# A change to a kernel

A Trainium2 kernel in raw Bass. Each change is traced through the code before it is run; then its result is given, and at the end why.

## The inputs

From the reference program:

~~~python
kernel_name = 'mk_perceiver_d2_seqx_r4_5ff850'
~~~

The reference program's inputs, by name, type and shape:

~~~text
x: float32 [64, 32, 256]
ctx_1024: float32 [64, 257, 256]
mask_BxSxS2_ik1: int32 [64, 32, 257]
L0_xattn_wq: float32 [256, 256]
L0_xattn_wk: float32 [256, 256]
L0_xattn_wv: float32 [256, 256]
L0_xattn_w_out: float32 [256, 256]
L0_attn_W1: float32 [256, 1536]
L0_attn_b1: float32 [1536]
L0_attn_W2: float32 [512, 256]
L0_attn_b2: float32 [256]
L0_attn_init_h: float32 [512]
L0_ffn_Wg: float32 [256, 8]
L0_ffn_W1: float32 [8, 256, 1024]
L0_ffn_b1: float32 [8, 1024]
L0_ffn_W2: float32 [8, 1024, 256]
L0_ffn_b2: float32 [8, 256]
L0_ffn_Ws1: float32 [256, 1024]
L0_ffn_bs1: float32 [1024]
L0_ffn_Ws2: float32 [1024, 256]
L0_ffn_bs2: float32 [256]
L1_xattn_wq: float32 [256, 256]
L1_xattn_bq: float32 [256]
L1_xattn_wk: float32 [256, 256]
L1_xattn_bk: float32 [256]
L1_xattn_wv: float32 [256, 256]
L1_xattn_bv: float32 [256]
L1_attn_Wq: float32 [256, 256]
L1_attn_bq: float32 [256]
L1_attn_Wk: float32 [256, 256]
L1_attn_bk: float32 [256]
L1_attn_Wv: float32 [256, 256]
L1_attn_bv: float32 [256]
L1_ffn_gate_w: float32 [16, 256]
L1_ffn_gate_bias: float32 [16]
L1_ffn_w1: float32 [16, 192, 256]
L1_ffn_w2: float32 [16, 256, 192]
L1_ffn_w3: float32 [16, 192, 256]
L1_ffn_ws1: float32 [192, 256]
L1_ffn_ws2: float32 [256, 192]
L1_ffn_ws3: float32 [192, 256]
~~~

## The kernel

This version passes the check below. Parts that the changes do not touch are left out, as marked.

~~~python
from contextlib import ExitStack
import numpy as np
import concourse.bass as bass
from concourse import mybir
F32 = mybir.dt.float32
BF16 = mybir.dt.bfloat16
F16 = mybir.dt.float16
I32 = mybir.dt.int32
U32 = mybir.dt.uint32
ALU = mybir.AluOpType
ACT = mybir.ActivationFunctionType
AX = mybir.AxisListType
P = 128
B, S, D = 64, 32, 256
SK = 257
T = B * S
# ... lines 17 to 19 left out
NT = T // P
# ... lines 21 to 25 left out
E1, I1, K1 = 16, 192, 4
# ... lines 27 to 33 left out
class Count:
    def __init__(self, sem, credit=0, unit=1):
        self.sem, self.credit, self.unit, self.base = sem, credit, unit, 0
    def at(self, n):
        return (n + self.credit + self.base) * self.unit
    def next(self):
        self.base += 1
        return self.at(0)
class Core:
    def __init__(self, nc, ctx, dram):
        self.nc, self.ctx, self.dram = nc, ctx, dram
        self.counts = []
    def sb(self, name, shape, dt=F32, ctx=None):
        if ctx is not None:
            name = f"{self.stage}_{name}"
        return (ctx or self.ctx).enter_context(self.nc.sbuf_tensor(name, shape, dt))
    def count(self, name, credit=0, unit=1):
        self.counts.append(Count(self.ctx.enter_context(self.nc.semaphore(name)), credit, unit))
        return self.counts[-1]
def group(g):
# ... lines 54 to 60 stand in the diff
    g = np.arange(16)[None, :]
    parts = {
        "ident": p == c,
        "pair": p // HD % 2 == np.arange(2 * S)[None, :] // S,
        "repeat": p % S == np.arange(2 * S)[None, :] % S,
        "causal": np.where((p // S == c // S) & (c <= p), 0.0, MASKED),
# ... lines 67 to 73 stand in the diff
def start(k):
    nc, d = k.nc, k.dram
    with nc.Block() as block:
        @block.sync
        def _(sp):
            for g in range(G):
                sp.dma_start(k.x[:, tiles_of(g), :], d["x"][g * TG:(g + 1) * TG, :].rearrange("(t p) d -> p t d", p=P)).then_inc(k.x_loaded[g].sem, 16)
        @block.scalar
        def _(act):
            act.dma_start(k.consts[:, :], d["consts"]).then_inc(k.consts_loaded.sem, 16)
        @block.gpsimd
        def _(pool):
            for s in k.counts:
                if s.credit:
                    pool.sem_inc(s.sem, s.credit * s.unit)
        @block.vector
        def _(dve):
            dve.memset(k.ones_row[:, :], 1.0)
            dve.memset(k.ones_h[:, :], 1.0)
            dve.memset(k.eps[:, :], EPS / NS ** 2)
# ... lines 94 to 104 left out
        self.fetch, self.prepare, self.rows, self.units = fetch, prepare, rows, units
def boundary(k, b):
    nc, ps = k.nc, k.ps
    H = NT // 2
    PB, TB = 0, 2
    k.entered += 1
    e = k.entered
    with ExitStack() as ctx, nc.Block() as block:
# ... lines 113 to 117 left out
        raw = [k.sb(f"raw_{n}", [P, k.dram[n].shape[0] // P, k.dram[n].shape[1]], ctx=ctx) for n in b.split]
# ... lines 119 to 129 left out
        def _(sp):
            for n, t in zip(b.split, raw):
                sp.dma_start(t[:, :, :], k.dram[n].rearrange("(c p) n -> p c n", p=P)).then_inc(k.split_loaded.sem, 16)
            for n in b.plain:
                sp.dma_start(k.w[n][:, :, :], k.dram[n].rearrange("(c p) n -> p c n", p=P)).then_inc(k.plain_loaded.sem, 16)
            if b.fetch:
                b.fetch(sp)
            if b.rows:
                for t in range(NT):
                    sp.wait_ge(k.l_low.sem, k.l_low.at(t + 1))
                    sp.dma_start(k.n_rows[t * P:(t + 1) * P, :], row[t % 4][:, :, :].rearrange("p x d -> p (x d)")).then_inc(k.l_rows[t % 4].sem, 16)
                for q in range(4):
                    sp.wait_ge(k.l_rows[q].sem, k.l_rows[q].at(NT // 4))
            sp.wait_ge(k.plain_loaded.sem, k.plain_loaded.at(len(b.plain)))
# ... lines 144 to 180 left out
                act.activation(k.ident_h[:, :], k.c["ident"], ACT.Copy).then_inc(k.ident_ready.sem, 1)
# ... lines 182 to 278 left out
    k.first = False
# ... lines 280 to 285 left out
        last = pe.matmul(k.ps[:, 4 + u % 4, :], w[:, c, m * P:(m + 1) * P], x[:, c, group(g)], start=(n == 0), stop=(n == len(products) - 1))
# ... lines 287 to 304 left out
def heads_attention(k, stage):
    nc, ps, c_ = k.nc, k.ps, k.c
# ... lines 307 to 327 left out
    with ExitStack() as ctx:
# ... lines 329 to 343 left out
        KB, VB, TB, OB, SB = 0, 1, 2, 3, 4
        wk, wv = k.w["L0_xattn_wk_t"], k.w["L0_xattn_wv_t"]
        pair = c_["pair"]
        def after(i, p, n):
            return i + (p + n) // 2, (p + n) % 2
        with nc.Block() as block:
            @block.sync
            def _(sp):
                def fetch(i, p):
                    b = 2 * i + p
                    sp.wait_ge(k.a_centred.sem, k.a_centred.at(b - 1))
                    sp.dma_start(ctx_t[p][:, :, :], k.dram["ctx_t"][bass.ds(b, 1), :, :].rearrange("o (c p) n -> p (o c) n", p=P)).then_inc(k.a_ctx[p].sem, 16)
                    sp.wait_ge(k.a_maskb.sem, k.a_maskb.at(b - 1))
                    for r in range(4):
                        sp.dma_start(mask_i[p][r * S:(r + 1) * S, :], k.dram["mask"][bass.ds(b, 1), :, :].rearrange("o s n -> (o s) n")).then_inc(k.a_mask[p].sem, 16)
                with sp.Fori(0, B // 2) as i:
                    fetch(i, 0)
                    fetch(i, 1)
            @block.tensor
            def _(pe):
# ... lines 364 to 385 left out
                def scores(i, p):
# ... lines 387 to 389 left out
                    for c in range(C):
                        for r in range(4):
                            rows = slice(r * S, (r + 1) * S)
# ... lines 393 to 395 left out
                    for c in range(C):
                        for r in range(4):
                            rows = slice(r * S, (r + 1) * S)
# ... lines 399 to 588 left out
    nc, ps = k.nc, k.ps
    N = 2
# ... lines 591 to 635 left out
            def _(act):
                act.activation(g_init[:, 0, :], init[:, 0, :], ACT.Sigmoid).then_inc(k.r_init.sem, 1)
                act.wait_ge(k.r_init.sem, 2)
                for u in range(G * J):
                    j, p = u % J, u % N
                    act.wait_ge(k.r_proj.sem, k.r_proj.at(u + 1))
                    if u >= N:
                        act.wait_ge(k.r_scan.sem, k.r_scan.at(u - N + 1))
                    for part in (1, 2, 0):
                        act.activation(sig[p][:, part, :], ps[:, 3 * (u % 2) + part, :], ACT.Sigmoid, scale=1 / (WS * NS), bias=bias1[:, 0, part * J + j:part * J + j + 1])
                    act.activation(val[p][:, :], ps[:, 3 * (u % 2), :], ACT.Identity, scale=1 / (WS * NS), bias=bias_half[:, j:j + 1]).then_inc(k.r_sig.sem, 1)
# ... lines 647 to 692 left out
            def _(pool):
                for t in range(NT):
                    pool.tensor_tensor(k.x[:, t, :], k.x[:, t, :], bias2[:, 0, :], ALU.add).then_inc(k.r_biased.sem, 1)
def top8(k, dve, values, v8, i8, i8f):
    for t in range(NT):
        last = dve.max(v8[:, t, :], values[:, t, :])
# ... lines 699 to 701 left out
        last = dve.max_index(i8[:, t, :], v8[:, t, :], values[:, t, :])
# ... lines 703 to 706 left out
class Mixture:
    def __init__(self, n, experts, chosen, blocks, width, shared_weight):
        self.n, self.E, self.K, self.blocks, self.width, self.shared_weight = n, experts, chosen, blocks, width, shared_weight
        self.tiles = T * chosen // P + experts - 1
# ... lines 711 to 725 stand in the diff
    E, K, NTL = mix.E, mix.K, mix.tiles
    LB, PB, SB = 7, 6, 5
    with ExitStack() as ctx, nc.Block() as block:
        hot = k.sb("hot", [P, K, E, NT], ctx=ctx)
# ... lines 730 to 735 left out
        need_i = k.sb("need_i", [P, E], I32, ctx=ctx)
        need = k.sb("need", [P, E], ctx=ctx)
        ones_e = k.sb("ones_e", [P, E], ctx=ctx)
# ... lines 739 to 744 stand in the diff
        hi_f = k.sb("hi_f", [P, K, NT], ctx=ctx)
# ... lines 746 to 753 stand in the diff
        def _(pe):
            for t in range(NT):
                products = [(w, x, c) for w, x in three(wg, (k.n_h, k.n_l)) for c in range(C)]
                for n, (w, x, c) in enumerate(products):
                    last = pe.matmul(ps[:, LB, t * E:(t + 1) * E], x[:, c, t * P:(t + 1) * P], w[:, c, :], start=(n == 0), stop=(n == len(products) - 1))
            last.then_inc(k.m_logits.sem, 1)
# ... lines 760 to 775 stand in the diff
        @block.sync
        def _(sp):
            first = mix.E * mix.blocks
            for q in range(mix.blocks):
                sp.wait_ge(k.t_wlow.sem, k.t_wlow.at(max(q - 1, 0)))
                sp.dma_start(raw[q % 2][:, :], k.dram[f"m{mix.n}_w"][first + q, :, :]).then_inc(k.t_raw[q % 2].sem, 16)
        @block.gpsimd
        def _(pool):
            first = mix.E * mix.blocks
            for q in range(mix.blocks):
                pool.wait_ge(k.t_raw[q % 2].sem, k.t_raw[q % 2].at(q // 2 + 1))
                pool.tensor_scalar(wh[:, first + q, :], raw[q % 2][:, :], WS, 1.0, ALU.mult, ALU.mult)
                pool.tensor_scalar(raw[q % 2][:, :], raw[q % 2][:, :], WS, 1.0, ALU.mult, ALU.mult).then_inc(k.t_cast.sem, 1)
                pool.wait_ge(k.t_cast.sem, k.t_cast.at(q + 1))
                pool.tensor_tensor(wl[:, first + q, :], raw[q % 2][:, :], wh[:, first + q, :], ALU.subtract).then_inc(k.t_wlow.sem, 1)
        @block.vector
        def _(dve):
# ... lines 793 to 796 left out
            dve.tensor_copy(iota_h[:, :], c_["iota"])
            choose(dve)
            iota = c_["iota"][:, 0:E].unsqueeze(2).broadcast_to([P, E, NT])
# ... lines 800 to 805 left out
            for kk in range(2, K):
                dve.tensor_tensor(tmp[:, :, :], tmp[:, :, :], hot[:, kk, :, :], ALU.add).then_inc(k.m_chain.sem, 1)
# ... lines 808 to 815 left out
            dve.tensor_scalar(need_i[:, :], upto[:, :, NT - 1], float(P - 1), None, ALU.add).then_inc(k.m_chain.sem, 1)
            dve.tensor_tensor(tmp[:, :, :], upto[:, :, :], total[:, :, :], ALU.subtract)
            dve.wait_ge(k.m_chain.sem, k.m_chain.next())
            dve.tensor_scalar(need_i[:, :], need_i[:, :], 7, None, ALU.arith_shift_right).then_inc(k.m_chain.sem, 1)
# ... lines 820 to 825 left out
            tile = c_["iota"][:, 0:NTL].unsqueeze(2).broadcast_to([P, NTL, E])
# ... lines 827 to 830 left out
            dve.scalar_tensor_tensor(place[:, :, :], begins[:, :].unsqueeze(2).broadcast_to([P, E, NT]), float(P), place[:, :, :], ALU.mult, ALU.add).then_inc(k.m_chain.sem, 1)
            dve.wait_ge(k.m_chain.sem, k.m_chain.next())
            dve.tensor_scalar(exp_f[:, 0:NTL], exp_f[:, 0:NTL], float(E - 1), None, ALU.min).then_inc(k.m_chain.sem, 1)
            dve.wait_ge(k.m_chain.sem, k.m_chain.next())
            for j in range(AT_ONCE - 2, -1, -1):
                digits = exp_f[:, AT_ONCE - 1:AT_ONCE - 1 + NTL] if j == AT_ONCE - 2 else packed[:, :]
                dve.scalar_tensor_tensor(packed[:, :], digits, float(E1), exp_f[:, j:j + NTL], ALU.mult, ALU.add).then_inc(k.m_chain.sem, 1)
                dve.wait_ge(k.m_chain.sem, k.m_chain.next())
            dve.tensor_copy(r.expert[:, :], packed[:, :])
            for kk in range(K):
                dve.tensor_tensor(hot[:, kk, :, :], hot[:, kk, :, :], place[:, :, :], ALU.mult).then_inc(k.m_chain.sem, 1)
                dve.wait_ge(k.m_chain.sem, k.m_chain.next())
# ... lines 843 to 864 stand in the diff
        s.base += n
def experts_of(k, eng, mix, r, s, n):
    packed = eng.value_load(r.expert[0:1, s:s + 1], min_val=0, max_val=E1 ** AT_ONCE - 1)
    return [k.nc.snap((packed >> 4 * j) & (E1 - 1), engines=[eng.engine], min_val=0, max_val=mix.E - 1) for j in range(n)]
class Experts:
    def __init__(self, k, eng, mix, r, tiles):
        self.k, self.eng, self.mix, self.r, self.tiles = k, eng, mix, r, tiles
# ... lines 872 to 882 left out
def first_tiles(k, mix, wh, wl, b1, r=None):
    nc, ps = k.nc, k.ps
    shared = r is None
    N = NT if shared else mix.tiles
    F = mix.feeds
    HALF, PER = F0 // 2, FC // 2
    UB, YB, XB = 0, 4, 6
    with ExitStack() as ctx, nc.Block() as block:
# ... lines 891 to 893 left out
        if shared:
            raw = [k.sb(f"raw{p}", [P, mix.width], ctx=ctx) for p in range(2)]
        else:
            y = [k.sb(f"{name}_y{p}", [P, D], ctx=ctx) for p in range(2)]
            rows = [k.sb(f"rows{b}", [P, 2 * D], F16, ctx=ctx) for b in range(4)]
# ... lines 899 to 904 left out
        def _(pe):
            experts = Experts(k, pe, mix, r, N)
            def turn(s):
                pe.wait_ge(k.t_rows[s % 4].sem, k.t_rows[s % 4].at(s // 4 + 1))
# ... lines 909 to 955 left out
        def _(act):
# ... lines 957 to 968 left out
            def cast(q):
                act.wait_ge(k.t_raw[q % 2].sem, k.t_raw[q % 2].at(q // 2 + 1))
                act.activation(wh[:, q, :], raw[q % 2][:, :], ACT.Copy, scale=WS).then_inc(k.t_cast.sem, 1)
            silu(0)
            silu(1)
            for s in range(N):
                if s + 2 < N:
                    silu(s + 2)
                if shared:
                    for q in range(s * F, (s + 1) * F):
# ... lines 979 to 985 stand in the diff
            def take(s):
                dve.wait_ge(k.t_trans.sem, k.t_trans.at(s + 1))
                dve.wait_ge(k.t_up.sem, k.t_up.at(2 * (s - 1)))
                dve.tensor_copy(x_s[s % 2][:, :, :, :].rearrange("p x c n -> p (x c n)"), ps[:, XB + s % 2, 0:D].bitcast(F16)).then_inc(k.t_xcopied.sem, 1)
            def split(s):
                dve.wait_ge(k.t_down.sem, k.t_down.at(s - 1))
                for n in range(2):
# ... lines 993 to 997 left out
                    dve.scalar_tensor_tensor(low, h, HS, high, ALU.mult, ALU.subtract).then_inc(k.t_low.sem, 1)
            def add(s):
                dve.wait_ge(k.t_down.sem, k.t_down.at(s + 1))
                dve.scalar_tensor_tensor(k.x[:, s, :], ps[:, YB + s % 2, 0:D], mix.shared_weight / (WS * HS), k.x[:, s, :], ALU.mult, ALU.add).then_inc(k.t_ycopied.sem, 1)
            def cast_low(q):
                dve.wait_ge(k.t_cast.sem, k.t_cast.at(q + 1))
                dve.scalar_tensor_tensor(wl[:, q, :], raw[q % 2][:, :], WS, wh[:, q, :], ALU.mult, ALU.subtract).then_inc(k.t_wlow.sem, 1)
# ... lines 1005 to 1010 left out
            for s in range(N):
# ... lines 1012 to 1015 left out
                if shared:
                    add(s)
                    for q in range(s * F, (s + 1) * F):
# ... lines 1019 to 1041 stand in the diff
        s.base += 2 * N
    if shared:
        for s in (k.t_cast, k.t_wlow):
            s.base += N * F
# ... lines 1046 to 1054 left out
def second_tiles(k, mix, wh, wl, r):
    nc, ps = k.nc, k.ps
    N = NT + mix.tiles
    R = 8
# ... lines 1059 to 1061 left out
    with ExitStack() as ctx, nc.Block() as block:
        h32 = [k.sb(f"h{b}", [P, 2, P], ctx=ctx) for b in range(4)]
        hs = [k.sb(f"hs{b}", [P, 3, P], F16, ctx=ctx) for b in range(4)]
        raw = [k.sb(f"raw{b}", [P, mix.width], ctx=ctx) for b in range(4)]
        y = [k.sb(f"y{b}", [P, D], ctx=ctx) for b in range(4)]
        rows = [k.sb(f"rows{b}", [P, 2 * D], F16, ctx=ctx) for b in range(R)]
# ... lines 1068 to 1075 left out
        def _(pe):
            shared, routed = Experts(k, pe, mix, None, NT), Experts(k, pe, mix, r, mix.tiles)
            def expert(u):
                return shared.of(u) if u < NT else routed.of(u - NT)
            def turn(u):
                s = u - NT
                pe.wait_ge(k.t_rows[s % R].sem, k.t_rows[s % R].at(s // R + 1))
# ... lines 1083 to 1086 left out
                last.then_inc(k.t_trans.sem, 1)
# ... lines 1088 to 1100 left out
            def descend(u, j):
                e, out, h = expert(u), ps[:, YB + u % 2, 0:D], hs[u % 4]
                if j == 0:
# ... lines 1104 to 1106 left out
                    else:
                        pe.wait_ge(k.t_ycopied.sem, k.t_ycopied.at(u - NT - 1))
# ... lines 1109 to 1127 left out
        def _(act):
            def take(u):
                s = u - NT
                act.wait_ge(k.t_trans.sem, k.t_trans.at(s + 1))
                act.wait_ge(k.t_up.sem, k.t_up.at(u - 3))
                act.activation(x_s[u % 4][:, :, :, :].rearrange("p x c n -> p (x c n)"), ps[:, XB + s % 2, 0:D].bitcast(F16), ACT.Copy).then_inc(k.t_xcopied.sem, 1)
# ... lines 1134 to 1137 left out
            def cast(e):
                act.wait_ge(k.t_raw[e % 4].sem, k.t_raw[e % 4].at(e // 4 + 1))
                act.activation(wh[:, e, :], raw[e % 4][:, :], ACT.Copy, scale=WS).then_inc(k.t_cast.sem, 1)
# ... lines 1141 to 1147 stand in the diff
            for u in range(N):
                if NT <= u + 3 < N:
                    take(u + 3)
# ... lines 1151 to 1157 left out
        def _(dve):
            def gate(u):
# ... lines 1160 to 1169 left out
                dve.tensor_tensor(z[REST:P, 2, :], h[0:REST, 1, :], z[0:REST, 2, :], ALU.subtract).then_inc(k.t_low.sem, 1)
# ... lines 1171 to 1173 left out
            def cast_low(e):
                dve.wait_ge(k.t_cast.sem, k.t_cast.at(e + 1))
                dve.scalar_tensor_tensor(wl[:, e, :], raw[e % 4][:, :], WS, wh[:, e, :], ALU.mult, ALU.subtract).then_inc(k.t_wlow.sem, 1)
# ... lines 1177 to 1184 left out
                    cast_low(e)
        @block.sync
        def _(sp):
# ... lines 1188 to 1203 stand in the diff
    for s in (k.t_cast, k.t_wlow):
        s.base += mix.E
    for s in (k.t_trans, k.t_xcopied, k.t_ycopied):
        s.base += mix.tiles
    for b in range(4):
        k.t_raw[b].base += mix.E // 4
# ... lines 1210 to 1216 stand in the diff
    with ExitStack() as ctx, nc.Block() as block:
        y = [k.sb(f"c_y{p}", [P, K, D], ctx=ctx) for p in range(4)]
        if biases is not None:
# ... lines 1220 to 1235 stand in the diff
                pe.wait_ge(k.m_cw.sem, k.m_cw.at(1))
                for t in range(NT):
                    last = pe.transpose(ps[0:E + 1, t // 4, (t % 4) * P:(t % 4 + 1) * P], cw[:, t, :], c_["ident"])
                last.then_inc(k.m_cwt.sem, 1)
                pe.wait_ge(k.g_weights.sem, k.g_weights.at(1))
                for s in range(NT // 2):
                    pe.wait_ge(k.g_based.sem, k.g_based.at(s - 3))
                    for t in (2 * s, 2 * s + 1):
                        last = pe.matmul(ps[:, CB + s % 4, t % 2 * D:(t % 2 + 1) * D], cw_t[:, t * P:(t + 1) * P], biases[:, :], start=True, stop=True)
                    last.then_inc(k.g_biased.sem, 1)
        @block.vector
        def _(dve):
            if biases is not None:
                dve.memset(cw[:, :, E:E + 1], mix.shared_weight)
                for n in range(K):
                    last = dve.tensor_tensor(hot[:, n, :, :], c_["iota"][:, 0:E].unsqueeze(1).broadcast_to([P, NT, E]), r.choice[:, :, n:n + 1].broadcast_to([P, NT, E]), ALU.is_equal)
                last.then_inc(k.m_chain.sem, 1)
                dve.wait_ge(k.m_chain.sem, k.m_chain.next())
                for n in range(K):
                    last = dve.tensor_tensor(hot[:, n, :, :], hot[:, n, :, :], r.w[:, n, :].unsqueeze(2).broadcast_to([P, NT, E]), ALU.mult)
                last.then_inc(k.m_chain.sem, 1)
                dve.wait_ge(k.m_chain.sem, k.m_chain.next())
# ... lines 1258 to 1283 stand in the diff
    return octets[:, bass.ds(q * size + 2 * lo, 2 * n)].bitcast(F16)
def stage_first_mixture_and_attentions(k):
    nc, ps = k.nc, k.ps
    mix = MIX0
# ... lines 1288 to 1292 left out
        boundary(k, Boundary(weights, rows=True))
# ... lines 1294 to 1299 left out
def route_first(k, mix, wh, wl, r, b1, b2):
    nc, ps = k.nc, k.ps
    with ExitStack() as ctx:
# ... lines 1303 to 1310 left out
        def choose(dve):
# ... lines 1312 to 1315 left out
            dve.tensor_tensor(ex[:, :, :], v8[:, :, :], v8[:, :, 0:1].broadcast_to([P, NT, 8]), ALU.subtract).then_inc(k.m_shift.sem, 1)
# ... lines 1317 to 1328 left out
            def _(sp):
                sp.dma_start(b1[:, :], k.dram["m0_b1"]).then_inc(k.m_bias.sem, 16)
                sp.dma_start(b2[:, :], k.dram["m0_b2"]).then_inc(k.m_bias.sem, 16)
                sp.wait_ge(k.m_bias.sem, 32)
        route(k, mix, k.w["L0_ffn_Wg"], wh, wl, scores, choose, r)
class Ring:
# ... lines 1335 to 1338 left out
        self.rows = k.sb("b_ctx", [P, self.SLOTS, QB, 2, D], ctx=ctx)
        self.last = k.sb("b_ctx_last", [QB, self.SLOTS, D], ctx=ctx)
# ... lines 1341 to 1343 left out
    def fetch_rows(self, eng, n):
        k, a = self.k, n % self.SLOTS
        rows = k.dram["ctx"][n * QB:(n + 1) * QB, :, :]
# ... lines 1347 to 1349 left out
QB = 4
# ... lines 1351 to 1368 left out
def single_attention(k, stage, qp_t, ring, combine_with):
    nc, ps, c_ = k.nc, k.ps, k.c
# ... lines 1371 to 1409 left out
    with ExitStack() as ctx:
# ... lines 1411 to 1419 left out
        SB, TB, OB, FB = 0, 3, 5, 7
# ... lines 1421 to 1424 left out
            def _(sp):
                for n in range(A, NQ):
                    sp.wait_ge(k.b_scored.sem, k.b_scored.at(n - A + 1))
                    ring.fetch_turned(sp, n)
                    sp.wait_ge(k.b_out.sem, k.b_out.at(n - A + 1))
                    ring.fetch_rows(sp, n)
            @block.gpsimd
            def _(pool):
                for t in range(NT):
                    pool.tensor_tensor(k.x[:, t, :], k.x[:, t, :], k.w["L1_xattn_bv"][:, 0, :], ALU.add)
# ... lines 1435 to 1452 left out
                    pe.transpose(ps[0:QB, TB + p, 2 * P:3 * P], pn_l[p][:, :], c_["ident"]).then_inc(k.b_trans.sem, 1)
# ... lines 1454 to 1482 left out
            def _(act):
                def exponential(n):
                    act.wait_ge(k.b_max.sem, k.b_max.at(n + 1))
                    act.wait_ge(k.b_normed.sem, k.b_normed.at(n - 2))
                    act.activation(probs[n % 3][:, :], ps[:, SB + n % 3, 0:SK], ACT.Exp, bias=neg_max[:, n:n + 1], accum_out=sums[:, n:n + 1]).then_inc(k.b_exp.sem, 1)
                def outputs(n):
                    act.wait_ge(k.b_out.sem, k.b_out.at(n + 1))
                    act.wait_ge(k.b_oturned.sem, k.b_oturned.at(n - 1))
                    act.activation(o_s[n % 2][:, :], ps[:, OB + n % 2, 0:D], ACT.Copy).then_inc(k.b_ocopied.sem, 1)
                def outputs_turned(n):
                    act.wait_ge(k.b_oturned.sem, k.b_oturned.at(n + 1))
                    act.activation(o_t[:, :, tokens(n)], ps[:, FB, 0:2 * P].rearrange("p (c q) -> p c q", c=C), ACT.Copy).then_inc(k.b_taken.sem, 1)
                exponential(0)
                exponential(1)
                for n in range(NQ + 2):
                    if n > 0 and n <= NQ:
                        outputs(n - 1)
                    if n + 2 < NQ:
                        exponential(n + 2)
                    if n > 1:
                        outputs_turned(n - 2)
# ... lines 1504 to 1515 left out
                    dve.tensor_scalar(pn_l[p][:, :], c_["sequence"], inv[:, n:n + 1], probs[n % 3][:, 2 * P:SK], ALU.mult, ALU.mult).then_inc(k.b_normed.sem, 1)
# ... lines 1517 to 1531 left out
def causal_attention(k, stage, q_t, k_t):
    nc, ps, c_ = k.nc, k.ps, k.c
# ... lines 1534 to 1536 left out
    with ExitStack() as ctx:
# ... lines 1538 to 1545 left out
        VB, SB, TB, OB = 0, 2, 5, 6
# ... lines 1547 to 1549 left out
        with nc.Block() as block:
            @block.gpsimd
            def _(pool):
                for t in range(NT):
                    pool.tensor_tensor(k.x[:, t, :], k.x[:, t, :], bias[:, 0, :], ALU.add).then_inc(k.c_biased.sem, 1)
# ... lines 1555 to 1572 left out
                    pe.transpose(ps[:, TB, 0:P], pn[t % 3][:, :], c_["ident"]).then_inc(k.c_trans.sem, 1)
# ... lines 1574 to 1593 left out
            def _(act):
                def take_values(t):
                    act.wait_ge(k.c_valued.sem, k.c_valued.at(t + 1))
                    act.wait_ge(k.c_out.sem, k.c_out.at(t - 3))
                    act.activation(v[t % 4][:, :], ps[:, VB + t % 2, 0:D], ACT.Copy, scale=1 / (WS * NS)).then_inc(k.c_vcopied.sem, 1)
                def exponential(t):
                    act.wait_ge(k.c_max.sem, k.c_max.at(t + 1))
                    act.wait_ge(k.c_normed.sem, k.c_normed.at(t - 2))
                    act.activation(probs[t % 3][:, :], ps[:, SB + t % 3, 0:P], ACT.Exp, scale=scale, bias=shift[:, t:t + 1], accum_out=sums[:, t:t + 1]).then_inc(k.c_exp.sem, 1)
                exponential(0)
                exponential(1)
                take_values(0)
                take_values(1)
                for t in range(2, NT):
                    exponential(t)
                    take_values(t)
            @block.vector
            def _(dve):
                def maximum(t):
                    dve.wait_ge(k.c_scored.sem, k.c_scored.at(t + 1))
                    dve.tensor_reduce(top[:, t:t + 1], ps[:, SB + t % 3, 0:P], AX.X, ALU.max, negate=True).then_inc(k.c_top.sem, 1)
# ... lines 1615 to 1651 left out
def stage_second_mixture(k):
    nc, ps = k.nc, k.ps
    mix = MIX1
    with ExitStack() as stage:
        r = Routing(k, mix, stage)
        weights = stage_weights(k, stage, ["L1_ffn_gate_bias"], ["L1_ffn_gate_w_t"])
        boundary(k, Boundary(weights, rows=True))
        with ExitStack() as ctx:
# ... lines 1660 to 1666 stand in the diff
    gate_bias = k.w["L1_ffn_gate_bias"]
    with ExitStack() as ctx:
        sc = k.sb("sc", [P, NT, E1], ctx=ctx)
        sb = k.sb("sbias", [P, NT, NG, EG], ctx=ctx)
        pair = k.sb("pair", [P, 6, NT, NG], ctx=ctx)
# ... lines 1672 to 1678 left out
        def scores(act):
            act.wait_ge(k.m_logits.sem, k.m_logits.at(1))
            act.activation(sc[:, :, :].rearrange("p t e -> p (t e)"), ps[:, 7, 0:NT * E1], ACT.Sigmoid, scale=1 / (WS * NS)).then_inc(k.m_expd.sem, 1)
        def choose(dve):
            dve.wait_ge(k.m_expd.sem, k.m_expd.at(1))
            flat = sb[:, :, :, :].rearrange("p t g e -> p t (g e)")
            dve.tensor_tensor(flat, sc[:, :, :], gate_bias[:, 0:1, :].broadcast_to([P, NT, E1]), ALU.add).then_inc(k.m_chain.sem, 1)
# ... lines 1686 to 1691 left out
            for n in range(1, len(pairs)):
                dve.tensor_tensor(pair[:, 0, :, :], pair[:, 0, :, :], pair[:, n, :, :], ALU.max).then_inc(k.m_chain.sem, 1)
# ... lines 1694 to 1699 left out
            dve.tensor_tensor(ranks[1], other, own, ALU.is_equal).then_inc(k.m_chain.sem, 1)
            dve.wait_ge(k.m_chain.sem, k.m_chain.next())
            earlier = c_["earlier"].unsqueeze(1).broadcast_to([P, NT, NG * NG])
            dve.tensor_tensor(rank[:, 1, :, :], rank[:, 1, :, :], earlier, ALU.mult).then_inc(k.m_chain.sem, 1)
# ... lines 1704 to 1706 left out
            dve.tensor_reduce(allowed[:, :, :], ranks[2], AX.X, ALU.add).then_inc(k.m_chain.sem, 1)
# ... lines 1708 to 1710 left out
            dve.tensor_tensor(masked[:, :, :].rearrange("p t (g e) -> p t g e", g=NG), sb[:, :, :, :], allowed[:, :, :].unsqueeze(3).broadcast_to([P, NT, NG, EG]), ALU.add).then_inc(k.m_chain.sem, 1)
# ... lines 1712 to 1714 left out
                last = dve.tensor_tensor(one[:, n, :, :], c_["iota"][:, 0:E1].unsqueeze(1).broadcast_to([P, NT, E1]), r.choice[:, :, n:n + 1].broadcast_to([P, NT, E1]), ALU.is_equal)
# ... lines 1716 to 1725 left out
            dve.tensor_reduce(z[:, 0, :], r.w[:, :, :].rearrange("p k t -> p t k"), AX.X, ALU.add).then_inc(k.m_chain.sem, 1)
# ... lines 1727 to 1733 left out
def build(nc, dram):
    with ExitStack() as ctx:
        k = Core(nc, ctx, dram)
        k.ps = ctx.enter_context(nc.psum_tensor("ps", [P, 8, 512], F32))
        k.x = k.sb("x_sb", [P, NT, D])
# ... lines 1739 to 1741 left out
        k.c, at = {}, 0
# ... lines 1743 to 1749 left out
        k.before_h = k.sb("before_h", [P, P], F16)
        k.ident_bf = k.sb("ident_bf", [P, P], BF16)
        k.repeat_bf = k.sb("repeat_bf", [P, 2 * S], BF16)
        k.causal_bf = k.sb("causal_bf", [P, P], BF16)
# ... lines 1754 to 1760 stand in the diff
        k.l_varied = k.count("l_varied")
        k.l_std = k.count("l_std")
        k.l_inv = k.count("l_inv")
# ... lines 1764 to 1812 left out
        k.m_chain = k.count("m_chain")
        k.m_logits = k.count("m_logits")
# ... lines 1815 to 1821 stand in the diff
        k.m_cwt = k.count("m_cwt")
        k.t_trans = k.count("t_trans", 8)
# ... lines 1824 to 1829 left out
        k.t_ycopied = k.count("t_ycopied", 2)
        k.t_added = k.count("t_added", 2)
        k.t_cast = k.count("t_cast", 2)
# ... lines 1833 to 1838 stand in the diff
        k.b_normed = k.count("b_normed", 3)
        k.b_tcopied = k.count("b_tcopied", 2)
# ... lines 1841 to 1861 left out
        k.out_stored = k.count("out_stored", unit=16)
        k.a_last = k.count("a_last", unit=16)
        k.m_bias = k.count("m_bias", unit=16)
        k.a_ctx = [k.count(f"a_ctx{p}", unit=16) for p in range(2)]
        k.a_mask = [k.count(f"a_mask{p}", unit=16) for p in range(2)]
        k.t_raw = [k.count(f"t_raw{p}", unit=16) for p in range(4)]
# ... lines 1868 to 1875 stand in the diff
        for s in STAGES:
# ... lines 1877 to 1887 stand in the diff
    T_ = np.transpose
    a = {
        "x": i["x"].reshape(T, D), "consts": const_table(),
        "ctx_t": T_(i["ctx_1024"], (0, 2, 1)), "ctx_last_t": i["ctx_1024"][:, SK - 1, :].T, "ctx": i["ctx_1024"], "mask": i["mask_BxSxS2_ik1"],
# ... lines 1892 to 1916 left out
def kernel(**inputs):
# ... lines 1918 to 1921 left out
    dram = {n: nc.dram_tensor(f"in_{n}", a.shape, mybir.dt.from_np(a.dtype), kind="ExternalInput").ap() for n, a in arrays.items()}
    dram["out"] = nc.dram_tensor("out_0_dram", [T, D], F32, kind="ExternalOutput").ap()
# ... lines 1924 to 1926 left out
~~~

## The check

Each version is built for the chip and then run in the instruction-level simulator with its race detector on. The run must end, and the outputs must be finite and agree with the reference within bounds. A version can fail by a data race, a semaphore race, a deadlock, NaN or inf, wrong values, a read of memory that it has not written, or a refusal by the build. The simulator fills memory that was never written with NaN and refuses most reads of bytes that still belong to an earlier tile. The race detector takes semaphore waits and drains, with what follows from them, as order. Queue order serves between TensorE's matmuls and transposes, except in the row-tile case below; on another engine it does not order a compute instruction's write after an earlier compute instruction's read, whatever the distance. It also counts as data races, when nothing orders them, two engines on one PSUM bank and 32-partition quadrant, reads included; two matmuls from different row tiles of one tiling mode into one bank and quadrant; and two Pool instructions in which different Q7 cores both read or both write the same 16 partitions, the cores being counted from each operand's start partition. A wait on an engine's compute instruction covers its earlier compute instructions. Most reads of SBUF or PSUM bytes last written under another tensor's name are refused, padding included.

## Change 1, to the kernel above

~~~diff
--- before.py
+++ after.py
@@ -54,7 +54,8 @@
     return bass.ds(g * TG, TG)
 def tiles_of(g):
     return slice(g * TG // P, (g + 1) * TG // P)
-CONST = {"ident": P, "pair": 2 * S, "repeat": 2 * S, "causal": P, "iota": P, "earlier": 16, "before": P, "token": NT, "sequence": P // S}
+SLOT_TILES = T * K1 // P + E1 - 1
+CONST = {"ident": P, "pair": 2 * S, "repeat": 2 * S, "causal": P, "iota": P, "earlier": 16, "before": P, "token": NT, "spare": SLOT_TILES, "sequence": P // S}
 def const_table():
     p = np.arange(P)[:, None]
     c = np.arange(P)[None, :]
@@ -67,7 +68,8 @@
         "iota": np.broadcast_to(c, (P, P)),
         "earlier": np.broadcast_to(g % 4 < g // 4, (P, 16)),
         "before": p < c,
-        "token": p + P * np.arange(NT)[None, :],
+        "token": 1 + p + P * np.arange(NT)[None, :],
+        "spare": 1 + K1 * T + p + P * np.arange(SLOT_TILES)[None, :],
         "sequence": p // S == np.arange(P // S)[None, :],
     }
     return np.concatenate([np.asarray(parts[n], np.float32) for n in CONST], axis=1)
@@ -711,15 +713,14 @@
         self.feeds = blocks * experts // NT
 MIX0 = Mixture(0, E0, K0, 4, F0, 0.1)
 MIX1 = Mixture(1, E1, K1, 1, 2 * C * I1 + 2 * D, 1.0)
-MAX_TILES = max(MIX0.tiles, MIX1.tiles)
 AT_ONCE = 6
 FC = F0 // P
 class Routing:
     def __init__(self, k, mix, ctx):
         self.w = k.sb("r_w", [P, mix.K, NT], ctx=ctx)
         self.choice = k.sb("r_choice", [P, NT, 8], ctx=ctx)
-        self.slot = k.sb("r_slot", [P, NT, mix.K], I32, ctx=ctx)
-        self.table = k.sb("r_table", [P, mix.tiles], I32, ctx=ctx)
+        self.token = k.sb("r_token", [P, mix.tiles], I32, ctx=ctx)
+        self.dest = k.sb("r_dest", [P, mix.tiles], I32, ctx=ctx)
         self.expert = k.sb("r_expert", [P, mix.tiles], I32, ctx=ctx)
 def route(k, mix, wg, wh, wl, scores, choose, r):
     nc, ps, c_ = k.nc, k.ps, k.c
@@ -739,6 +740,9 @@
         ends = k.sb("ends", [P, E], ctx=ctx)
         begins = k.sb("begins", [P, E], ctx=ctx)
         slot_f = k.sb("slot_f", [P, K, NT], ctx=ctx)
+        slot_i = k.sb("slot_i", [P, K, NT], I32, ctx=ctx)
+        which = k.sb("which", [P, K, NTL], ctx=ctx)
+        row_f = k.sb("row_f", [P, 4, NTL], ctx=ctx)
         lo_i = k.sb("lo_i", [P, K, NT], I32, ctx=ctx)
         hi_i = k.sb("hi_i", [P, K, NT], I32, ctx=ctx)
         lo_f = k.sb("lo_f", [P, K, NT], ctx=ctx)
@@ -746,8 +750,8 @@
         ends_le = k.sb("ends_le", [P, NTL, E], ctx=ctx)
         exp_f = k.sb("exp_f", [P, NTL + AT_ONCE - 1], ctx=ctx)
         packed = k.sb("packed", [P, NTL], ctx=ctx)
-        hot_lo = [k.sb(f"hot_lo{p}", [P, P], F16, ctx=ctx) for p in range(2)]
-        hot_hi = [k.sb(f"hot_hi{p}", [P, NTL], F16, ctx=ctx) for p in range(2)]
+        hot_lo = [k.sb(f"hot_lo{p}", [P, P], F16, ctx=ctx) for p in range(4)]
+        hot_hi = [k.sb(f"hot_hi{p}", [P, NTL], F16, ctx=ctx) for p in range(4)]
         iota_h = k.sb("iota_h", [P, P], F16, ctx=ctx)
         raw = [k.sb(f"shared_raw{p}", [P, mix.width], ctx=ctx) for p in range(2)]
         @block.tensor
@@ -760,16 +764,11 @@
             pe.wait_ge(k.m_counted.sem, k.m_counted.at(1))
             pe.matmul(ps[:, PB, 0:E * NT], k.before_h[:, :], any_h[:, :, :].rearrange("p e t -> p (e t)"), start=True, stop=True)
             pe.matmul(ps[:, PB, E * NT:2 * E * NT], k.ones_h[:, :], any_h[:, :, :].rearrange("p e t -> p (e t)"), start=True, stop=True).then_inc(k.m_prefixed.sem, 1)
-            def add_to_table(u, p, first, final):
-                pe.wait_ge(k.m_onehot.sem, k.m_onehot.at(u + 1))
-                pe.matmul(ps[:, SB, 0:NTL], hot_lo[p][:, :], hot_hi[p][:, :], start=first, stop=final).then_inc(k.m_placed.sem, 1)
             for kk in range(K):
-                add_to_table(kk, kk % 2, kk == 0, False)
-            with pe.Fori(1, NT - 1) as t:
-                for kk in range(K):
-                    add_to_table(t * K + kk, kk % 2, False, False)
-            for kk in range(K):
-                add_to_table((NT - 1) * K + kk, kk % 2, False, kk == K - 1)
+                for t in range(NT):
+                    u = kk * NT + t
+                    pe.wait_ge(k.m_onehot.sem, k.m_onehot.at(u + 1))
+                    pe.matmul(ps[:, SB, kk * NTL:(kk + 1) * NTL], hot_lo[u % 4][:, :], hot_hi[u % 4][:, :], start=(t == 0), stop=(t == NT - 1)).then_inc(k.m_placed.sem, 1)
         @block.scalar
         def _(act):
             scores(act)
@@ -843,22 +842,32 @@
                 last = dve.tensor_reduce(slot_f[:, kk, :], hot[:, kk, :, :].rearrange("p e t -> p t e"), AX.X, ALU.add)
             last.then_inc(k.m_chain.sem, 1)
             dve.wait_ge(k.m_chain.sem, k.m_chain.next())
-            dve.tensor_copy(r.slot[:, :, :].rearrange("p t k -> p k t"), slot_f[:, :, :]).then_inc(k.m_chain.sem, 1)
-            dve.wait_ge(k.m_chain.sem, k.m_chain.next())
-            dve.tensor_scalar(lo_i[:, :, :], r.slot[:, :, :].rearrange("p t k -> p k t"), P - 1, None, ALU.bitwise_and)
-            dve.tensor_scalar(hi_i[:, :, :], r.slot[:, :, :].rearrange("p t k -> p k t"), 7, None, ALU.arith_shift_right).then_inc(k.m_chain.sem, 1)
+            dve.tensor_copy(slot_i[:, :, :], slot_f[:, :, :]).then_inc(k.m_chain.sem, 1)
+            dve.wait_ge(k.m_chain.sem, k.m_chain.next())
+            dve.tensor_scalar(lo_i[:, :, :], slot_i[:, :, :], P - 1, None, ALU.bitwise_and)
+            dve.tensor_scalar(hi_i[:, :, :], slot_i[:, :, :], 7, None, ALU.arith_shift_right).then_inc(k.m_chain.sem, 1)
             dve.wait_ge(k.m_chain.sem, k.m_chain.next())
             dve.tensor_copy(lo_f[:, :, :], lo_i[:, :, :])
             dve.tensor_copy(hi_f[:, :, :], hi_i[:, :, :]).then_inc(k.m_chain.sem, 1)
             dve.wait_ge(k.m_chain.sem, k.m_chain.next())
-            with dve.Fori(0, NT) as t:
-                for kk in range(K):
-                    u, p = t * K + kk, kk % 2
-                    dve.wait_ge(k.m_placed.sem, k.m_placed.at(u - 1))
-                    dve.tensor_scalar(hot_lo[p][:, :], iota_h[:, :], lo_f[:, kk, bass.ds(t, 1)], c_["token"][:, bass.ds(t, 1)], ALU.is_equal, ALU.mult)
-                    dve.tensor_scalar(hot_hi[p][:, :], iota_h[:, 0:NTL], hi_f[:, kk, bass.ds(t, 1)], None, ALU.is_equal).then_inc(k.m_onehot.sem, 1)
+            for kk in range(K):
+                for t in range(NT):
+                    u = kk * NT + t
+                    dve.wait_ge(k.m_placed.sem, k.m_placed.at(u - 3))
+                    dve.tensor_scalar(hot_lo[u % 4][:, :], iota_h[:, :], lo_f[:, kk, t:t + 1], c_["token"][:, t:t + 1], ALU.is_equal, ALU.mult)
+                    dve.tensor_scalar(hot_hi[u % 4][:, :], iota_h[:, 0:NTL], hi_f[:, kk, t:t + 1], None, ALU.is_equal).then_inc(k.m_onehot.sem, 1)
             dve.wait_ge(k.m_placed.sem, k.m_placed.at(NT * K))
-            dve.tensor_copy(r.table[:, :], ps[:, SB, 0:NTL])
+            held = ps[:, SB, 0:K * NTL].rearrange("p (k n) -> p k n", k=K)
+            dve.scalar_tensor_tensor(which[:, :, :], held, 0.5, c_["iota"][:, 0:K].unsqueeze(2).broadcast_to([P, K, NTL]), ALU.is_gt, ALU.mult)
+            dve.tensor_reduce(row_f[:, 0, :], held.rearrange("p k n -> p n k"), AX.X, ALU.add).then_inc(k.m_chain.sem, 1)
+            dve.wait_ge(k.m_chain.sem, k.m_chain.next())
+            dve.tensor_reduce(row_f[:, 1, :], which[:, :, :].rearrange("p k n -> p n k"), AX.X, ALU.add)
+            dve.scalar_tensor_tensor(row_f[:, 2, :], row_f[:, 0, :], 0.5, c_["spare"][:, 0:NTL], ALU.is_lt, ALU.mult)
+            dve.tensor_scalar(r.token[:, :], row_f[:, 0, :], 1.0, 0.0, ALU.subtract, ALU.max).then_inc(k.m_chain.sem, 1)
+            dve.wait_ge(k.m_chain.sem, k.m_chain.next())
+            dve.scalar_tensor_tensor(row_f[:, 3, :], row_f[:, 1, :], float(T), row_f[:, 0, :], ALU.mult, ALU.add).then_inc(k.m_chain.sem, 1)
+            dve.wait_ge(k.m_chain.sem, k.m_chain.next())
+            dve.scalar_tensor_tensor(r.dest[:, :], row_f[:, 3, :], 1.0, row_f[:, 2, :], ALU.subtract, ALU.add)
     for s, n in ((k.m_logits, 1), (k.m_counted, 1),
                  (k.m_prefixed, 1), (k.m_onehot, NT * K), (k.m_placed, NT * K), (k.m_shift, 1), (k.m_expd, 1), (k.t_cast, mix.blocks),
                  (k.t_wlow, mix.blocks), (k.t_raw[0], (mix.blocks + 1) // 2), (k.t_raw[1], mix.blocks // 2)):
@@ -979,7 +988,8 @@
                         cast(q)
                 else:
                     act.wait_ge(k.t_down.sem, k.t_down.at(s + 1))
-                    act.wait_ge(k.t_stored[s % 2].sem, k.t_stored[s % 2].at(s // 2))
+                    if s >= 2:
+                        act.wait_ge(k.t_stored[s % 2].sem, k.t_stored[s % 2].at(s // 2))
                     act.activation(y[s % 2][:, :], ps[:, YB + s % 2, 0:D], ACT.Copy, scale=1 / (WS * HS)).then_inc(k.t_ycopied.sem, 1)
         @block.vector
         def _(dve):
@@ -1019,23 +1029,27 @@
                         cast_low(q)
         @block.sync
         def _(sp):
-            for s in range(N):
-                if shared:
-                    for q in range(s * F, (s + 1) * F):
-                        sp.wait_ge(k.t_wlow.sem, k.t_wlow.at(q - 1))
-                        sp.dma_start(raw[q % 2][:, :], k.dram[f"m{mix.n}_w"][q, :, :]).then_inc(k.t_raw[q % 2].sem, 16)
-                else:
-                    sp.wait_ge(k.t_ycopied.sem, k.t_ycopied.at(s + 1))
-                    sp.dma_start(k.y_rows[s * P:(s + 1) * P, :], y[s % 2][:, :]).then_inc(k.t_stored[s % 2].sem, 16)
-            if not shared:
-                for p in range(2):
-                    sp.wait_ge(k.t_stored[p].sem, k.t_stored[p].at((N + 1 - p) // 2))
+            if shared:
+                for q in range(N * F):
+                    sp.wait_ge(k.t_wlow.sem, k.t_wlow.at(q - 1))
+                    sp.dma_start(raw[q % 2][:, :], k.dram[f"m{mix.n}_w"][q, :, :]).then_inc(k.t_raw[q % 2].sem, 16)
         @block.gpsimd
         def _(pool):
+            def gather(s):
+                pool.wait_ge(k.t_trans.sem, k.t_trans.at(s - 3))
+                pool.indirect_dma_start(rows[s % 4][:, :], None, k.n_rows, bass.IndirectOffsetOnAxis(ap=r.token[:, s:s + 1], axis=0)).then_inc(k.t_rows[s % 4].sem, 16)
+            def scatter(s):
+                pool.wait_ge(k.t_ycopied.sem, k.t_ycopied.at(s + 1))
+                pool.indirect_dma_start(k.y_rows, bass.IndirectOffsetOnAxis(ap=r.dest[:, s:s + 1], axis=0), y[s % 2][:, :], None).then_inc(k.t_stored[s % 2].sem, 16)
             if not shared:
+                for s in range(4):
+                    gather(s)
                 for s in range(N):
-                    pool.wait_ge(k.t_trans.sem, k.t_trans.at(s - 3))
-                    pool.indirect_dma_start(rows[s % 4][:, :], None, k.n_rows, bass.IndirectOffsetOnAxis(ap=r.table[:, s:s + 1], axis=0)).then_inc(k.t_rows[s % 4].sem, 16)
+                    if s + 4 < N:
+                        gather(s + 4)
+                    scatter(s)
+                for p in range(2):
+                    pool.wait_ge(k.t_stored[p].sem, k.t_stored[p].at((N + 1 - p) // 2))
     for s in (k.t_down, k.t_ycopied):
         s.base += N
     for s in (k.t_up, k.t_act, k.t_high, k.t_low):
@@ -1141,7 +1155,8 @@
             def result(u):
                 s = u - NT
                 act.wait_ge(k.t_down.sem, k.t_down.at(u + 1))
-                act.wait_ge(k.t_stored[s % 4].sem, k.t_stored[s % 4].at(s // 4))
+                if s >= 4:
+                    act.wait_ge(k.t_stored[s % 4].sem, k.t_stored[s % 4].at(s // 4))
                 act.activation(y[s % 4][:, :], ps[:, YB + u % 2, 0:D], ACT.Copy, scale=1 / (WS * HS)).then_inc(k.t_ycopied.sem, 1)
             silu(0)
             silu(1)
@@ -1188,16 +1203,22 @@
             for e in range(mix.E):
                 sp.wait_ge(k.t_wlow.sem, k.t_wlow.at(e - 3))
                 sp.dma_start(raw[e % 4][:, :], k.dram[f"m{mix.n}_w"][e, :, :]).then_inc(k.t_raw[e % 4].sem, 16)
-            for s in range(mix.tiles):
-                sp.wait_ge(k.t_ycopied.sem, k.t_ycopied.at(s + 1))
-                sp.dma_start(k.y_rows[s * P:(s + 1) * P, :], y[s % 4][:, :]).then_inc(k.t_stored[s % 4].sem, 16)
-            for b in range(4):
-                sp.wait_ge(k.t_stored[b].sem, k.t_stored[b].at((mix.tiles + 3 - b) // 4))
         @block.gpsimd
         def _(pool):
+            def gather(s):
+                pool.wait_ge(k.t_trans.sem, k.t_trans.at(s - R + 1))
+                pool.indirect_dma_start(rows[s % R][:, :], None, k.n_rows, bass.IndirectOffsetOnAxis(ap=r.token[:, s:s + 1], axis=0)).then_inc(k.t_rows[s % R].sem, 16)
+            def scatter(s):
+                pool.wait_ge(k.t_ycopied.sem, k.t_ycopied.at(s + 1))
+                pool.indirect_dma_start(k.y_rows, bass.IndirectOffsetOnAxis(ap=r.dest[:, s:s + 1], axis=0), y[s % 4][:, :], None).then_inc(k.t_stored[s % 4].sem, 16)
+            for s in range(R - 2):
+                gather(s)
             for s in range(mix.tiles):
-                pool.wait_ge(k.t_trans.sem, k.t_trans.at(s - R + 1))
-                pool.indirect_dma_start(rows[s % R][:, :], None, k.n_rows, bass.IndirectOffsetOnAxis(ap=r.table[:, s:s + 1], axis=0)).then_inc(k.t_rows[s % R].sem, 16)
+                if s + R - 2 < mix.tiles:
+                    gather(s + R - 2)
+                scatter(s)
+            for b in range(4):
+                pool.wait_ge(k.t_stored[b].sem, k.t_stored[b].at((mix.tiles + 3 - b) // 4))
     for s in (k.t_up, k.t_act, k.t_gated, k.t_high, k.t_low, k.t_down):
         s.base += N
     k.t_added.base += NT
@@ -1210,7 +1231,7 @@
         k.t_stored[b].base += (mix.tiles + 3 - b) // 4
     for b in range(R):
         k.t_rows[b].base += (mix.tiles + R - 1 - b) // R
-def combine(k, mix, r, biases=None, fetch=None):
+def combine(k, mix, r, biases=None, fetch=None, out=None):
     nc, ps, c_ = k.nc, k.ps, k.c
     E, K = mix.E, mix.K
     CB = 4
@@ -1220,16 +1241,23 @@
             cw_t = k.sb("cw_t", [E + 1, T], ctx=ctx)
             hot = k.sb("cw_hot", [P, K, NT, E], ctx=ctx)
             cw = k.sb("cw", [P, NT, E + 1], ctx=ctx)
-        @block.gpsimd
-        def _(pool):
+        @block.sync
+        def _(sp):
+            chosen = k.y_rows[0:K * T, :].rearrange("(k t p) d -> t p k d", k=K, p=P)
+            def store(t):
+                sp.wait_ge(k.g_added.sem, k.g_added.at(t + 1))
+                sp.dma_start(out[t * P:(t + 1) * P, :], k.x[:, t, :]).then_inc(k.out_stored.sem, 16)
             for t in range(NT):
-                pool.wait_ge(k.g_added.sem, k.g_added.at(t - 3))
-                for n in range(K):
-                    pool.indirect_dma_start(y[t % 4][:, n, :], None, k.y_rows[0:mix.tiles * P, :], bass.IndirectOffsetOnAxis(ap=r.slot[:, t, n:n + 1], axis=0)).then_inc(k.t_rows[t % 4].sem, 16)
-        if fetch is not None:
-            @block.sync
-            def _(sp):
+                sp.wait_ge(k.g_added.sem, k.g_added.at(t - 3))
+                sp.dma_start(y[t % 4][:, :, :], chosen[t]).then_inc(k.g_load[t % 4].sem, 16)
+                if out is not None and t >= 4:
+                    store(t - 4)
+            if fetch is not None:
                 fetch(sp)
+            if out is not None:
+                for t in range(NT - 4, NT):
+                    store(t)
+                sp.wait_ge(k.out_stored.sem, k.out_stored.at(NT))
         if biases is not None:
             @block.tensor
             def _(pe):
@@ -1258,26 +1286,28 @@
                 dve.tensor_tensor(cw[:, :, 0:E], hot[:, 0, :, :], hot[:, 1, :, :], ALU.add).then_inc(k.m_cw.sem, 1)
                 dve.wait_ge(k.m_cwt.sem, k.m_cwt.at(1))
                 dve.tensor_copy(cw_t[:, :].rearrange("e (g n) -> e g n", g=G), ps[0:E + 1, 0:G, :]).then_inc(k.g_weights.sem, 1)
-            for t in range(NT):
-                x = k.x[:, t, :]
-                if biases is not None and t % 2 == 0:
+            for t in range(0, NT, 2):
+                pair = (t, t + 1)
+                if biases is not None:
                     both = k.x[:, t:t + 2, :].rearrange("p t d -> p (t d)")
                     dve.wait_ge(k.g_biased.sem, k.g_biased.at(t // 2 + 1))
                     dve.tensor_tensor(both, both, ps[:, CB + t // 2 % 4, :], ALU.add).then_inc(k.g_based.sem, 1)
                     dve.wait_ge(k.g_based.sem, k.g_based.at(t // 2 + 1))
-                dve.wait_ge(k.t_rows[t % 4].sem, k.t_rows[t % 4].at(K * (t // 4 + 1)))
                 for n in range(K):
-                    last = dve.scalar_tensor_tensor(x, y[t % 4][:, n, :], r.w[:, n, t:t + 1], x, ALU.mult, ALU.add)
-                    if n < K - 1:
-                        last.then_inc(k.m_chain.sem, 1)
-                        dve.wait_ge(k.m_chain.sem, k.m_chain.next())
-                last.then_inc(k.g_added.sem, 1)
+                    for q in pair:
+                        if n == 0:
+                            dve.wait_ge(k.g_load[q % 4].sem, k.g_load[q % 4].at(q // 4 + 1))
+                        else:
+                            dve.wait_ge(k.g_part.sem, k.g_part.at((K - 1) * t + 2 * n - 1 + (q - t)))
+                        last = dve.scalar_tensor_tensor(k.x[:, q, :], y[q % 4][:, n, :], r.w[:, n, q:q + 1], k.x[:, q, :], ALU.mult, ALU.add)
+                        last.then_inc((k.g_part if n < K - 1 else k.g_added).sem, 1)
     k.g_added.base += NT
+    k.g_part.base += (K - 1) * NT
     if biases is not None:
         for s, n in ((k.m_cw, 1), (k.m_cwt, 1), (k.g_weights, 1), (k.g_biased, NT // 2), (k.g_based, NT // 2)):
             s.base += n
     for p in range(4):
-        k.t_rows[p].base += K * NT // 4
+        k.g_load[p].base += NT // 4
 def at_block(w, q, lo, n):
     size = 2 * w.shape[2]
     octets = w[:, :, :].rearrange("p q n -> p (q n)").bitcast(mybir.dt.uint8)
@@ -1660,7 +1690,7 @@
             wh, wl = (k.sb(f"m_w{x}", [P, E1 + 1, mix.width], F16, ctx=ctx) for x in "hl")
             route_second(k, mix, wh, wl, r)
             second_tiles(k, mix, wh, wl, r)
-        combine(k, mix, r)
+        combine(k, mix, r, out=k.dram["out"])
 def route_second(k, mix, wh, wl, r):
     nc, ps, c_ = k.nc, k.ps, k.c
     NG, EG = 4, E1 // 4
@@ -1754,7 +1784,7 @@
         k.w = {}
         k.entered = 0
         k.n_rows = nc.dram_tensor("n_rows", [T, 2 * D], F16, kind="Internal").ap()
-        k.y_rows = nc.dram_tensor("y_rows", [MAX_TILES * P, D], F32, kind="Internal").ap()
+        k.y_rows = nc.dram_tensor("y_rows", [K1 * T + SLOT_TILES * P, D], F32, kind="Internal").ap()
         k.l_made = k.count("l_made")
         k.l_added = k.count("l_added", 2)
         k.l_stats = k.count("l_stats")
@@ -1815,7 +1845,7 @@
         k.m_counted = k.count("m_counted")
         k.m_prefixed = k.count("m_prefixed")
         k.m_onehot = k.count("m_onehot", 2)
-        k.m_placed = k.count("m_placed", 2)
+        k.m_placed = k.count("m_placed", 4)
         k.m_shift = k.count("m_shift")
         k.m_expd = k.count("m_expd")
         k.m_cw = k.count("m_cw")
@@ -1833,6 +1863,7 @@
         k.t_wlow = k.count("t_wlow", 4)
         k.t_gated = k.count("t_gated")
         k.g_added = k.count("g_added", 8)
+        k.g_part = k.count("g_part")
         k.b_scored = k.count("b_scored", 4)
         k.b_out = k.count("b_out", 4)
         k.b_exp = k.count("b_exp", 3)
@@ -1868,8 +1899,9 @@
         k.l_rows = [k.count(f"l_rows{p}", unit=16) for p in range(4)]
         k.b_ctx_t = [k.count(f"b_ctx_t{p}", unit=16) for p in range(Ring.SLOTS)]
         k.b_ctx = [k.count(f"b_ctx{p}", unit=16) for p in range(Ring.SLOTS)]
+        k.g_load = [k.count(f"g_load{p}", unit=16) for p in range(4)]
         k.t_rows = [k.count(f"t_rows{p}", unit=16) for p in range(8)]
-        k.t_stored = [k.count(f"t_stored{p}", 1, unit=16) for p in range(4)]
+        k.t_stored = [k.count(f"t_stored{p}", unit=16) for p in range(4)]
         k.x_loaded = [k.count(f"x_loaded{g}", unit=16) for g in range(G)]
         start(k)
         stages = [stage_heads_and_recurrence, stage_first_mixture_and_attentions, stage_second_mixture]
@@ -1877,11 +1909,6 @@
             k.stage = stages[s].__name__
             k.first = s == STAGES[0]
             stages[s](k)
-        with nc.Block() as block:
-            @block.sync
-            def _(sp):
-                sp.dma_start(dram["out"].rearrange("(t p) d -> p t d", p=P), k.x[:, :, :]).then_inc(k.out_stored.sem, 16)
-                sp.wait_ge(k.out_stored.sem, k.out_stored.at(1))
 def columns(a):
     return np.ascontiguousarray(a.reshape(-1, P).T)
 def lay_out(i):
~~~

### Trace

1. Hunks in order.
 - CONST gains "spare", 79 columns (SLOT_TILES = 2048·4/128 + 15 = 79); "token" becomes 1-based.
 - MAX_TILES goes; Routing loses `slot` and `table`, gains `token` and `dest`.
 - route gains `slot_i`, `which`, `row_f` and four hot buffers.
 - PE: Fori loops become kk-major unrolled loops into column blocks of bank SB=5.
 - DVE: one-hots in the same order, then a token/dest computation.
 - first_tiles and second_tiles: stores move from SP to Pool scatters; ACT waits on `t_stored` are guarded.
 - combine: Pool gathers become SP loads on `g_load`; DVE works on tile pairs with `g_part`; optional store of `out`.
 - build: larger `y_rows`, `m_placed` credit 4, `t_stored` credit 0, `g_part`, `g_load`; final store block removed.

2. One-hot handshake. DVE waits `k.m_placed.at(u - 3)`, credit 4. u=0 asks 1 and has 4; u=3 asks 4; u=4 asks 5, so matmul 0, the last reader of `hot_lo[0]`, is done. For K=4, u=63 asks 64, i.e. matmuls 0 to 59 done; buffer 3 was last read by matmul 59. PE waits `m_onehot.at(u+1)`, raised by the `hot_hi` write, which follows the `hot_lo` write. Both bases grow by NT*K, matching 64 increments. No slot is overwritten early.

3. PSUM groups. For K=4 the output is `kk*NTL:(kk+1)*NTL`, ending at column 316 of 512. Does `start=(t == 0)` of group 1 destroy group 0? The Trainium skill's PSUM page says `first_mm` clears bits over the bank, not data; group 0 has finished its 16 matmuls by then, and nothing more is added to it. Groups follow one another because kk is the outer loop, so none is interrupted. DVE reads after `m_placed.at(NT * K)`, so no PE write meets the read.

4. Values. hot_lo is fp16 and holds token+1, at most 1+127+1920 = 2048, exactly representable. Each slot belongs to one (kk, token). Held slot: row0 = token+1, row1 = kk, row2 = 0; dest = kk·2048 + token+1−1. Empty slot: row0 = row1 = 0, row2 = 1+8192+p+128n, dest = 8192+p+128n, at most 18303; `y_rows` has 8192+79·128 = 18304 rows. Token of an empty slot is max(−1,0)=0. All fp32 integers here are below 2^24. Destinations are unique, which indirect scatter needs by the DMA page of the Trainium skill.

5. DVE chain after the table. `which` precedes the row0 reduce, whose increment is waited on and covers `which`. Then row1, row2 and token are issued; the last increments and is waited on; row3 likewise; dest follows. Every read-after-write has a wait between. `scalar_tensor_tensor` takes one PSUM input, `held`, and an SBUF iota broadcast, which is legal. The pointer scalars `lo_f` and `token` are both fp32.

6. first_tiles on Pool. gather(0..3) ask `t_trans.at(-3..0)`, met by credit 8. s=0: gather(4) waits for turn 0, then scatter(0) waits `t_ycopied.at(1)`. Can Pool order starve PE? gather(s+4) needs only turn(s), which precedes result s; rows through s+4 are issued before Pool waits for result s. With two `x_s` buffers and two XB banks, turn(s+4) needs tile s+2 copied, hence up(s) done, so PE cannot usefully be asked for more. ACT's result s needs store s−2, issued before gather(s+3). No cycle appears.

7. `t_stored` with credit 0. s=0,1 skip; s=2 asks at(1), the store of y[0]; the last, s=38 for 39 tiles, asks at(19), store 36. Only one store per semaphore is in flight, since store s+2 needs result s+2, which waited for store s. Pool ends on (N+1−p)//2. The second version does the same over four buffers: s=4 asks at(1). Bases are kept by context lines, the first_tiles ones being left out.

8. second_tiles: R=8; gathers 0..5 first, then gather(s+6) before scatter(s). gather(8) asks `at(1)`, turn 0. gather(s+6) needs turn s−2, long past by scatter(s). ACT takes u+3, so six rows of lead cover it. The PE lead itself is left out.

9. Concurrent scatters write the one tensor `k.y_rows`. Do scatter(s) and scatter(s+1) conflict? Both can be in flight, but step 4 makes their rows disjoint. Judged by actual bytes they do not meet; this is the access most open to a conservative detector.

10. combine loads. `chosen[t]` is [p,k,d] of rows k·2048+t·128+p, all written by step 4: every (kk, token) has one slot. SP waits `g_added.at(t-3)`, credit 8: t=4 asks tile 0 added, freeing y[0]. t=15 asks 12 tiles, so tile 11 in y[3] is finished. DVE waits `g_load[q%4].at(q//4+1)`; a second load on a semaphore follows the consumption of the first. Pair (4,5) needs tiles 0 and 1 added, which pair (0,1) gives. No deadlock.

11. `g_part` count. Before pair t there are (K−1)t increments. For K=4, t=2, n=1: q=2 asks 6+1=7, the n=0 add of tile 2; q=3 asks 8. n=3: 6+5=11 for q=2, its n=2 add. For t=14: 42+5+1=48 at q=15, n=3, the total (K−1)·16. With biases, the base add is waited on through `g_based` before n=0. g_added rises in tile order.

12. Output. store(t) waits `g_added.at(t+1)`; the loop stores 0..11, the tail 12..15, and `out_stored.at(16)` equals 16 stores. Later DVE writes touch other tiles. The removed final block's wait is thus replaced. With `fetch`, SP issues it after the loads; nothing printed in combine waits for it.

13. Space: route grows about 0.25+1.3+1.3+0.8 KiB plus small tables; the total cannot be formed. Other uses of `r.slot`, `r.table` or MAX_TILES in omitted lines are not visible; the printed users were all changed.

14. Weighing: no counted handshake fails. The riskiest access is the overlapping scatters into `y_rows`, closed by the unique `dest` rows, with `t_stored` waits ending before combine reads them. The forecast is a pass, with a little left for a data race between scatters.

Verdict before the run: it passes the check (chance of passing: 84 in 100).

### Result

The version passed the check.

## Why change 1 passed

A near version failed with a data race:

~~~text
RaceCondition: Single-core race (core 0)
READ(x_sb) without proper synchronization with prior op WRITE(x_sb) which is DVE instruction #2975, but this READ is only synchronized with DVE instructions through #2974.
[cut]
~~~

From that version to this one:

~~~diff
--- before.py
+++ after.py
@@ -1299,5 +1299,5 @@
                             dve.wait_ge(k.g_load[q % 4].sem, k.g_load[q % 4].at(q // 4 + 1))
                         else:
-                            dve.wait_ge(k.g_part.sem, k.g_part.at((K - 1) * q + n if q == t else (K - 1) * t + 2 * n))
+                            dve.wait_ge(k.g_part.sem, k.g_part.at((K - 1) * t + 2 * n - 1 + (q - t)))
                         last = dve.scalar_tensor_tensor(k.x[:, q, :], y[q % 4][:, n, :], r.w[:, n, q:q + 1], k.x[:, q, :], ALU.mult, ALU.add)
                         last.then_inc((k.g_part if n < K - 1 else k.g_added).sem, 1)
~~~

The weak point is the accumulation in `combine`. Each of the K adds reads and rewrites `k.x[:, q, :]`, and the two tiles of a pair alternate. The change removes the old `m_chain` wait after every add but the last, so one count must name the previous add on the same tile.

With K = 4, a pair starts after 3t `g_part` increments. Adds n = 0, 1, 2 raise counts 1 to 6, first tile before second. Add n on the first tile needs count 2n − 1, on the second 2n. The line `(K - 1) * t + 2 * n - 1 + (q - t)` gives exactly that.

The near version gave the second tile the same 2n, but the first tile n: right at n = 1 (1), short at n = 2 (2 instead of 3) and n = 3 (3 instead of 5). At n = 2 nothing covers the n = 1 add on that tile; the wait just before, for the second tile at n = 1, also asks 2. The message shows a READ of `x_sb` ordered through #2974 while the WRITE is #2975, one short; the pair is likely these two adds.

The rule is the check's: on VectorE the race detector takes semaphore waits and explicit drains, with what follows from them, as order; the Trainium skill's VectorE page says that the automatic DRAIN after each op does not make a same-engine read-after-write safe. The message agrees.

On a chip. No chip run of this version is shown, and a pass in the simulator leaves that open.

The trace in hindsight. The forecast was right. Step 11 decided it: counts 7 and 8 for t = 2, n = 1, then 11 at n = 3, and 48 at the end, all recounted and correct.

Step 13 is false in "0.25+1.3+1.3+0.8 KiB": `which` and `row_f` are each 4·79·4 = 1264 bytes, 1.23 KiB.

Step 14 named the scatters as the riskiest access, while the near version broke at the `g_part` wait that step 11 had closed.

Steps 6 and 8 rest partly on left-out PE lines. The pass settles, for the simulator, the scatter overlap doubted in step 9 and the space and unseen users left open in step 13.

To carry over. When chained in-place VectorE adds on two tiles are interleaved under one shared counter, number the increments in issue order and check, for each tile and every n, that the wait reaches that tile's previous add; n = 1 alone does not expose a wrong slope.
